# A change to a kernel

A Trainium2 kernel in raw Bass. Each change is traced through the code before it is run; then its result is given, and at the end why.

## The inputs

From the reference program:

~~~python
kernel_name = 'mk_decoder_postln_d1_seqx_r4_e4b050'
~~~

The reference program's inputs, by name, type and shape:

~~~text
x: float32 [16, 128, 256]
ctx_1024: float32 [16, 128, 256]
L0_attn_Wq: float32 [256, 1024]
L0_attn_Wkv: float32 [256, 2048]
L0_attn_Wo: float32 [1024, 256]
L0_attn_bo: float32 [256]
L0_xattn_igate_kernel: float32 [768, 4]
L0_xattn_igate_bias: float32 [4]
L0_xattn_fgate_kernel: float32 [768, 4]
L0_xattn_fgate_bias: float32 [4]
L0_xattn_rms_scale: float32 [64]
L0_ffn_gamma: float32 [256]
L0_ffn_beta: float32 [256]
L0_ffn_Wr: float32 [256, 8]
L0_ffn_br: float32 [8]
L0_ffn_W1: float32 [8, 256, 1024]
L0_ffn_b1: float32 [8, 1024]
L0_ffn_W2: float32 [8, 1024, 256]
L0_ffn_b2: float32 [8, 256]
~~~

## The kernel

This version passes the check below. Parts that the changes do not touch are left out, as marked.

~~~python
from contextlib import ExitStack
import concourse.bass as bass
from concourse import mybir
F32 = mybir.dt.float32
F32R = mybir.dt.float32r
I32 = mybir.dt.int32
U32 = mybir.dt.uint32
ALU = mybir.AluOpType
ACT = mybir.ActivationFunctionType
AX = mybir.AxisListType
P = 128
LN_EPS = 1e-5
# ... lines 13 to 16 left out
        self.eng, self.sem, self.base, self.k = eng, sem, 0, 0
    def start(self, base):
        self.base, self.k = base, 0
    def link(self, ins):
        self.k += 1
        ins.then_inc(self.sem, 1)
        self.eng.wait_ge(self.sem, self.base + self.k)
def decoder_layer(nc, x, ctx, wq, wkv, wo, bo, ig_w, ig_b, fg_w, fg_b, rms, gamma, beta,
                  wr, br, w1, b1, w2, b2, out):
    B, S, D = x.shape
    INNER = wq.shape[1]
    HD = 64
    NH = INNER // HD
    KC = D // P
    PAIRS = B // 2
    STEPS = 4
    IC = INNER // P
    SCALE = float(HD) ** -0.5
    XH = ig_w.shape[1]
    E, _, F = w1.shape
    FC = F // P
    QUADS = B // 4
    N_TILES = (2 * B * S + E + E * (P - 1)) // P
    MAX_E_TILES = B * S // P + 1
    REGION = MAX_E_TILES * P
    N_ROWS = (E + 1) * REGION
    assert S == P and D == 2 * P and NH == 16 and XH == 4 and XH * HD == D and N_TILES % 2 == 0
    es = ExitStack()
    with es:
        def sb(name, shape, dt=F32):
            return es.enter_context(nc.sbuf_tensor(name, shape, dt))
        def sem(name):
            return es.enter_context(nc.semaphore(name))
        ident = sb("ident", [P, P])
        xres = sb("xres", [P, B, D])
# ... lines 52 to 54 left out
        W_WORDS = KC * F + FC * D
        arena_at = nc.sbuf_base
        arena = sb("arena", [P, 4 * W_WORDS])
        RING = 3
        w_ring = over(0, arena_at, "w_ring", RING * 2 * W_WORDS)[:, :].rearrange("p (z n) -> p z n", z=RING)
        arena2_at = nc.sbuf_base
        arena2 = sb("arena2", [P, E * F])
        assert arena2_at == arena_at + 4 * 4 * W_WORDS and E * F == 2 * W_WORDS
        arena3_at = nc.sbuf_base
        arena3 = sb("arena3", [P, B * XH * (HD + 1)])
        hidT_hi = over(8 * F, arena3_at, "hidT_hi", 2 * F)[:, :].rearrange("p (z c t) -> p z c t", z=2, c=FC)
        work_at = nc.sbuf_base
        work = sb("work", [P, 3072])
# ... lines 68 to 73 left out
        w_raw = sb("w_raw", [P, W_WORDS])
# ... lines 75 to 78 left out
        wq_hi, wkv_hi, wo_hi = (
            over(4 * at, arena_at, name, n)[:, :].rearrange("p (c n) -> p c n", c=c)
            for at, name, n, c in ((0, "wq_hi", KC * INNER, KC), (KC * INNER, "wkv_hi", 2 * KC * INNER, KC),
# ... lines 82 to 86 left out
        off = [0]
        def carve(area, n):
            v = area[:, off[0]:off[0] + n]
            off[0] += n
            return v
        carve(arena, 3 * KC * INNER + IC * D)
        qT = carve(arena, IC * 2 * S).rearrange("p (c t) -> p c t", c=IC)
        kT = carve(arena, IC * 2 * S).rearrange("p (c t) -> p c t", c=IC)
        v_sb = carve(arena, 2 * INNER).rearrange("p (b n) -> p b n", b=2)
        pT = carve(arena, 8 * S)
        assert off[0] == 15360
        gdiff, cum = [carve(arena, 2 * S)[0:XH, :] for _ in range(2)]
        off[0] = 0
        xs = carve(arena2, 2 * D).rearrange("p (b d) -> p b d", b=2)
        xT2 = [sb(name, [P, KC, 2 * S], F32R) for name in ("xT2_hi", "xT2_lo")]
        xT_hi, xT_lo = ((over(4 * (off[0] + k * KC * 2 * S), arena2_at, name, KC * 2 * S)[:, :]
                         .rearrange("p (c t) -> p c t", c=KC), xT2[k]) for k, name in enumerate(("xT_hi", "xT_lo")))
        carve(arena2, 2 * KC * 2 * S)
        oT_hi, oT_lo = (over(4 * at, base, name, 2 * IC * S)[:, :].rearrange("p (b c t) -> p b c t", b=2, c=IC)
                        for at, base, name in ((off[0], arena2_at, "oT_hi"), (0, norms_at, "oT_lo")))
        carve(arena2, 2 * IC * S)
        probs = carve(arena2, 2 * 8 * S).rearrange("p (u n) -> p u n", u=2)
        yln = carve(arena2, 2 * D).rearrange("p (b d) -> p b d", b=2)
        bo_rep = carve(arena2, D)
        assert off[0] == 6400
        AUG = P + 2
        u = carve(arena2, 2 * KC * AUG).rearrange("p (n e) -> p n e", e=AUG)
        gmax, softp = [carve(arena2, 2 * S)[0:XH, :] for _ in range(2)]
        dec = work[:, 1024:2048].rearrange("p (b h t) -> p b h t", b=2, h=XH)
        x1T, ctxT = ((work[:, at:at + KC * 2 * S].rearrange("p (c t) -> p c t", c=KC), sb(name, [P, KC, 2 * S]))
                     for at, name in ((2048, "x1T2"), (2560, "ctxT2")))
        BH = B * XH
        off[0] = 2048
        gamma_rep = carve(norms, D)
        beta_rep = carve(norms, D)
        off[0] = 0
        xn_all = arena3[:, 0:B * D].rearrange("p (b d) -> p b d", b=B)
        off[0] = 0
        logit, ex, is_top, chosen, rank = (carve(work, 2 * E).rearrange("p (b e) -> p b e", e=E) for _ in range(5))
        hot, of_hot = (carve(work, 4 * E).rearrange("p (k b e) -> p k b e", k=2, e=E) for _ in range(2))
        top, tot, inv = (carve(work, 2) for _ in range(3))
        best = carve(work, 4).rearrange("p (k b) -> p k b", k=2)
        wide = carve(work, E * N_TILES)
        tile_f, first_f = (carve(work, N_TILES) for _ in range(2))
        n1, tiles_e, ends, apart = (carve(work, E) for _ in range(4))
        assert off[0] <= 1024
        b1_rep = nc.alloc_sbuf_tensor_at("b1_rep", [P, RING * F], F32, offset=wq_lo_at)[:, :]\
            .rearrange("p (z f) -> p z f", z=RING)
        off[0] = 0
        xg = [carve(work, D) for _ in range(2)]
        ysb = [carve(work, D) for _ in range(2)]
# ... lines 138 to 146 stand in the diff
        gws = sb("gws", [P, KC, GR])
        ib = sb("ib", [XH, 1])
        fb = sb("fb", [XH, 1])
        wr_sb = sb("wr_sb", [P, KC, E])
        br_rep = sb("br_rep", [P, E])
        rms_rep = sb("rms_rep", [P, HD])
        wgt = sb("wgt", [P, B, E])
# ... lines 154 to 165 left out
        mv4 = sb("mv4", [P, 4, 2])
        ve4 = sb("ve4", [P, 4])
        rstd4 = sb("rstd4", [P, 4])
        shift4 = sb("shift4", [P, 4])
        score = sb("score", [P, 2, B])
        slot = sb("slot", [P, 2, B], U32)
        zeros = sb("zeros", [P, D])
# ... lines 173 to 176 left out
        iotile = sb("iotile", [P, N_TILES])
        iorow = sb("iorow", [P, N_TILES])
        chosen_sum = sb("chosen_sum", [P, B + 1, E])
        tile_row = sb("tile_row", [P, N_TILES], I32)
        zslot_f = sb("zslot_f", [E, 1])
        zslot = sb("zslot", [E, 1], U32)
# ... lines 183 to 188 stand in the diff
        own_row = sb("own_row", [P, 2 * B])
        of_idx = zeros[:, :].rearrange("p (b e) -> p b e", e=E)
        tile_e = sb("tile_e", [P, N_TILES], I32)
        tile_end = sb("tile_end", [P, E], I32)
        off[0] = 0
        wgtT = carve(norms, B * S)[0:E, :]
        twice = tri[:, :]
        gmax_dram = nc.dram_tensor("gmax_dram", [PAIRS, XH, 2 * S], F32, kind="Internal").ap()
        xg_dram = nc.dram_tensor("xg_dram", [N_ROWS, D], F32, kind="Internal").ap()
        y_dram = nc.dram_tensor("y_dram", [N_TILES * P, D], F32, kind="Internal").ap()
# ... lines 199 to 205 left out
        banks = es.enter_context(nc.psum_tensor("bank", [P, 8 * 512], F32))
        bank = [banks[:, 512 * i:512 * (i + 1)] for i in range(8)]
        ps_ring = [*bank[0:6], bank[7]]
        ps_score = banks[:, 2 * 512:4 * 512]
        ps_pT = banks[:, 4 * 512:6 * 512]
        ps_oT = bank[6]
        ps_wo = bank[7]
        wgt_banks = (bank[0], bank[1], bank[2], bank[7])
# ... lines 214 to 239 left out
        var_ready = sem("var_ready")
        rstd_ready = sem("rstd_ready")
        x1_ready = sem("x1_ready")
        dve_step = sem("dve_step")
        stats_seen = sem("stats_seen")
        stored = sem("stored")
        zeros_ready = sem("zeros_ready")
        zeros_stored = sem("zeros_stored")
        aug_ready = sem("aug_ready")
        ctx_loaded = [sem(f"ctx_loaded{k}") for k in range(2)]
        gw_cleared = sem("gw_cleared")
        small_loaded = sem("small_loaded")
        gws_ready = sem("gws_ready")
        rms_ready = sem("rms_ready")
        gates_read = sem("gates_read")
# ... lines 255 to 264 left out
        pool_seen = sem("pool_seen")
# ... lines 266 to 285 left out
        w_split = sem("w_split")
# ... lines 287 to 289 left out
        hidT_split = sem("hidT_split")
        xgT_done = sem("xgT_done")
        hid_done = sem("hid_done")
        hid_biased = sem("hid_biased")
# ... lines 294 to 299 stand in the diff
        c_ready = sem("c_ready")
        csum_done = sem("csum_done")
        dterm_ready = sem("dterm_ready")
        wgtT_done = sem("wgtT_done")
        wgtT_copied = sem("wgtT_copied")
        part_done = sem("part_done")
        part_read = sem("part_read")
        out_ready = sem("out_ready")
# ... lines 308 to 310 left out
        y_stored = [sem(f"y_stored{k}") for k in range(2)]
        gathered = [sem(f"gathered{k}") for k in range(PAIRS)]
# ... lines 313 to 315 left out
        def fillers(i, s):
# ... lines 317 to 322 left out
            if s == 1:
                return (of("T", i - 2) + of("L", i - 3) + of("X", i - 1) + of("x", i + 1) + of("v", i, 1, 0),
# ... lines 325 to 331 left out
        DRAIN = [("w", Z, 1, 0), ("C", Z), ("w", Z, 1, 1), ("N", A), ("T", Y), ("L", A), ("X", Z), ("U", Y, 0), ("G", Z),
                 ("R", A), ("U", Y, 1), ("T", Z), ("B", Z), ("S", Z), ("U", Z, 0), ("U", Z, 1), ("N", Y), ("L", Y),
# ... lines 334 to 338 left out
        for at_end, units in ((False, FIRST + [un for i in range(PAIRS) for s in range(STEPS) for part in fillers(i, s)
# ... lines 340 to 352 left out
        def ring(un):
            return [ps_ring[k] for k, _ in place[un]]
# ... lines 355 to 361 left out
        def _(sp):
# ... lines 363 to 368 left out
            sp.dma_start(bo_rep[:, :], bo[None, :].broadcast_to([P, D])).then_inc(bo_loaded, 16)
            sp.dma_start(xres[:, :, :], x.rearrange("b s d -> s b d")).then_inc(x_loaded, 16)
# ... lines 371 to 379 left out
            sp.dma_start(br_rep[:, :], br[None, :].broadcast_to([P, E])).then_inc(small_loaded, 16)
            sp.dma_start(rms_rep[:, :], rms[None, :].broadcast_to([P, HD])).then_inc(small_loaded, 16)
            sp.dma_start(gamma_rep, gamma[None, :].broadcast_to([P, D])).then_inc(gamma_loaded, 16)
            sp.dma_start(beta_rep, beta[None, :].broadcast_to([P, D])).then_inc(gamma_loaded, 16)
            done(sp, ("x", 0))
            sp.dma_start(xs[:, :, :], x[2:4].rearrange("b s d -> s b d")).then_inc(xs_loaded, 16)
            sp.wait_ge(zeros_ready, 1)
            def clear_rows(k):
                sp.dma_start(xg_dram.rearrange("(p r) d -> p r d", p=P)[:, k * ZERO_ROWS:(k + 1) * ZERO_ROWS, :],
                             zeros[:, :].unsqueeze(1).broadcast_to([P, ZERO_ROWS, D])).then_inc(zeros_stored, 16)
            def spread_maxima(p):
                sp.wait_ge(gmax_ready, p + 1)
                sp.dma_start(gmax_dram[p], gmax).then_inc(gmax_stored, 16)
                sp.wait_ge(gmax_stored, 16 * (p + 1))
                if p > 0:
                    done(sp, ("U", p - 1, 1))
                for b in range(2):
                    sp.dma_start(dec[:, b, :, :],
                                 gmax_dram[p:p + 1, :, b * S:(b + 1) * S].broadcast_to([P, XH, S]))\
                        .then_inc(mrep_loaded[b], 16)
            for i in range(PAIRS):
                for s in range(STEPS):
                    if s == 1 and i + 2 < PAIRS:
                        done(sp, ("x", i + 1))
                        sp.dma_start(xs[:, :, :], x[2 * i + 4:2 * i + 6].rearrange("b s d -> s b d"))\
                            .then_inc(xs_loaded, 16)
                    if 1 <= STEPS * i + s <= E + 1:
                        done(sp, {0: ("q", i, 3), 1: ("v", i, 1, 1), 2: ("k", i + 1, 1), 3: ("k", i + 1, 2)}[s])
                        clear_rows(STEPS * i + s - 1)
                    if s == 2 and i >= 2:
                        done(sp, ("U", i - 2, 1))
                        for b in range(2):
                            sp.dma_start(ctx_aug[:, i % 2, b, :, 1:P + 1],
                                         ctx[2 * i + b].rearrange("s (c e) -> s c e", c=KC))\
                                .then_inc(ctx_loaded[i % 2], 16)
                    if s == 2 and i >= 1:
                        spread_maxima(i - 1)
            def row_of(j):
                at = sp.value_load(tile_row[0:1, bass.ds(j, 1)], min_val=0, max_val=N_ROWS - P)
                return bass.ds(at, P)
            sp.wait_ge(route_ready, 1)
            ahead = [row_of(j) for j in range(2)]
            sp.wait_ge(scattered, 16 * 2 * B)
            for j in range(2):
                sp.dma_start(xg[j], xg_dram[ahead[j], :]).then_inc(xg_loaded[j], 16)
            for j in range(2, 4):
                rows = row_of(j)
                sp.wait_ge(xgT_done, j - 1)
                sp.dma_start(xg[j - 2], xg_dram[rows, :]).then_inc(xg_loaded[j - 2], 16)
            def slots(j, par, more):
# ... lines 430 to 433 left out
                sp.wait_ge(y_copied, j + 1)
                sp.dma_start(y_dram[bass.ds(j * P, P), :], ysb[par]).then_inc(y_stored[par], 16)
            with sp.Fori(0, N_TILES // 2 - 2) as t:
                for par in range(2):
                    slots(2 * t + par, par, True)
            for j in range(N_TILES - 4, N_TILES):
                slots(j, j % 2, False)
            for q in range(QUADS):
                sp.wait_ge(out_ready, 2 * q + 2)
                sp.dma_start(out[4 * q:4 * q + 4].rearrange("b s d -> s b d"), xres[:, 4 * q:4 * q + 4, :])\
# ... lines 444 to 446 left out
        def _(pool):
            pool.memset(ident[:, :], 0.0).then_inc(ident_ready, 1)
            pool.memset(gw[:, :, :], 0.0).then_inc(gw_cleared, 1)
            for at in (0, P + 1):
                pool.memset(ctx_aug[:, :, :, :, at:at + 1], 1.0).then_inc(aug_ready, 1)
            pool.memset(neghalf[:, :], -0.5).then_inc(ident_ready, 1)
            pool.memset(zeros[:, :], 0.0).then_inc(zeros_ready, 1)
# ... lines 454 to 459 left out
            pool.tensor_tensor(wo_lo[:, :, :], wo_raw, wo_hi.bitcast(F32), ALU.subtract).then_inc(wo_split, 1)
            pool.wait_ge(wo_split, 1)
            for to, n, step_, base in ((em8, E, 1, -E), (first_row, E, REGION, 1), (iotile, N_TILES, 1, 0),
                                       (iorow, N_TILES, P, 0)):
# ... lines 464 to 471 left out
            def load_raw(e, part):
                if part == 0:
                    pool.dma_start(w_raw[:, 0:KC * F].rearrange("p (c f) -> p c f", c=KC),
                                   w1[e].rearrange("(c p) f -> p c f", p=P)).then_inc(w_loaded[0], 16)
                else:
                    pool.dma_start(w_raw[:, KC * F:].rearrange("p (c n) -> p c n", c=FC),
                                   w2[e].rearrange("(c p) n -> p c n", p=P)).then_inc(w_loaded[1], 16)
            def load_bias(e):
                if e > 0:
                    pool.wait_ge(b1_loaded, 16 * e)
                pool.dma_start(b1_rep[:, e % RING, :], b1[e:e + 1, :].broadcast_to([P, F])).then_inc(b1_loaded, 16)
            def load_after_first(part):
                pool.wait_ge(w_split, part + 1)
# ... lines 485 to 490 stand in the diff
                pool.wait_ge(w_split, 4)
                for part in range(2):
                    load_raw(2, part)
            def split(e, part):
                n = (512, D)[part]
                half = slice(part * W_WORDS, (part + 1) * W_WORDS)
                both = w_ring[:, e % RING, half].rearrange("p (g k n) -> p g k n", k=2, n=n)
                raw = w_raw[:, part * KC * F:(part + 1) * KC * F].rearrange("p (g n) -> p g n", n=n)
                pool.wait_ge(w_loaded[part], 16 * e + 16)
                pool.tensor_copy(both[:, :, 0, :], raw).then_inc(w_rounded, 1)
                pool.wait_ge(w_rounded, 2 * e + part + 1)
                pool.tensor_tensor(both[:, :, 1, :], raw, both[:, :, 0, :].bitcast(F32), ALU.subtract)\
                    .then_inc(w_split, 1)
                if e + 1 < E:
                    pool.wait_ge(w_split, 2 * e + part + 1)
# ... lines 506 to 519 left out
            def scale_xn(p):
                xn2 = xn_all[:, 2 * p:2 * p + 2, :]
                pool.wait_ge(xn_normed, p + 1)
                pool.tensor_tensor(xn2, xn2, gamma_rep.unsqueeze(1).broadcast_to([P, 2, D]), ALU.mult)\
                    .then_inc(xn_scaled, 1)
                pool.wait_ge(xn_scaled, p + 1)
                pool.tensor_tensor(xn2, xn2, beta_rep.unsqueeze(1).broadcast_to([P, 2, D]), ALU.add)\
                    .then_inc(xn_ready, 1)
            def rstd_of(n):
                pool.wait_ge(var4_ready, n + 1)
                pool.tensor_tensor(rstd4[:, :], ve4[:, :], neghalf[:, 0:4], ALU.pow).then_inc(rstd4_ready, 1)
            def scatter(p):
# ... lines 532 to 534 left out
                for b in range(2 * p, 2 * p + 2):
                    for k in range(2):
                        pool.indirect_dma_start(xg_dram, bass.IndirectOffsetOnAxis(ap=slot[:, k, b:b + 1], axis=0),
# ... lines 538 to 540 left out
            for i in range(PAIRS):
                for s in range(STEPS):
# ... lines 543 to 581 left out
                split(2, part)
            pool.wait_ge(route_ready, 1)
            for e in range(RING, E):
                pool.wait_ge(y_done, pool.value_load(tile_end[0:1, e - RING:e - RING + 1], min_val=1, max_val=N_TILES))
                pool.sem_inc(pool_seen, 1)
# ... lines 587 to 604 stand in the diff
        def _(pe):
            def three(out, l_hi, l_lo, r_hi, r_lo, start, stop):
                pe.matmul(out, l_hi, r_hi, start=start, stop=False)
                pe.matmul(out, l_hi, r_lo, start=False, stop=False)
                return pe.matmul(out, l_lo, r_hi, start=False, stop=stop)
            def unit(un):
# ... lines 611 to 638 left out
                elif kind in "XC":
                    if kind == "X":
# ... lines 641 to 643 left out
                    for c in range(KC):
                        for b in range(2):
                            src = xres[:, 2 * p + b, c * P:(c + 1) * P] if kind == "X" else \
                                ctx_aug[:, p % 2, b, c, 1:P + 1]
                            last = pe.transpose(dst[:, (2 * c + b) * P:(2 * c + b + 1) * P], src, ident[:, :])
                elif kind == "G":
# ... lines 650 to 652 left out
                    read(pe, ("X", p))
# ... lines 654 to 659 left out
                elif kind == "S":
                    pe.wait_ge(em_ready, p + 1)
                    for k, rows in enumerate((gdiff, cum)):
                        for b in range(2):
                            at = (2 * k + b) * XH
                            last = pe.transpose(dst[:, at:at + XH], rows[:, b * S:(b + 1) * S], ident[0:XH, 0:XH])
                elif kind == "T":
                    if p < Y:
                        pe.wait_ge(pT_copied, STEPS * (p + 2) + 1)
# ... lines 669 to 675 left out
                elif kind == "B":
                    pe.wait_ge(gmax_ready, p + 1)
                    for h in range(XH):
                        at = h % 2 * 2 * S
                        last = pe.matmul(ring(un)[h // 2][:, at:at + 2 * S], ident[0:XH, h:h + 1].broadcast_to([XH, P]),
                                         gmax, start=True, stop=True)
                elif kind == "U":
# ... lines 683 to 685 left out
                    for h in range(XH):
                        c, at = h // 2, h % 2 * (HD + 1)
                        last = pe.matmul(dst[:, c * AUG + at:c * AUG + at + HD + 1], dec[:, b, h, :],
                                         ctx_aug[:, p % 2, b, c, at:at + HD + 1], start=True, stop=True)
# ... lines 690 to 703 left out
                else:
# ... lines 705 to 710 left out
                    if p == PAIRS - 1:
                        last = pe.matmul(dst[:, 2 * E:3 * E], ones[:, :], chosen_sum[:, B, :], start=True, stop=True)
                last.then_inc(proj_done, 1)
            def scores(n):
                half, b = step(n % STEPS)
# ... lines 716 to 728 left out
            def out_proj(i, b, half):
                pe.wait_ge(oT_split, i * STEPS + 2 * half + b + 1)
# ... lines 731 to 759 left out
            def weighted_sums(n):
                half, b = step(n % STEPS)
                read(pe, ("v", n // STEPS, b, half))
# ... lines 763 to 776 left out
            for i in range(PAIRS):
                for s in range(STEPS):
                    n = STEPS * i + s
                    before, after = fillers(i, s)
                    if n + 1 < STEPS * PAIRS:
# ... lines 782 to 786 left out
            def fill(n):
                for _ in range(n):
                    pe.matmul(bank[6][:, 0:P], ident[:, :], ident[:, :], start=True, stop=True)
# ... lines 790 to 794 left out
            def slot_transposes(j, par):
                pe.wait_ge(xg_loaded[par], 8 * (j - par) + 16)
                for c in range(KC):
                    last = pe.transpose(bank[0][:, c * P:(c + 1) * P], xg[par][:, c * P:(c + 1) * P], ident[:, :])
                last.then_inc(xgT_done, 1)
            def hidden(j, par, half, e):
                if half == 0:
                    pe.wait_ge(xgT_split, j + 1)
                    pe.wait_ge(b1_loaded, 16 * e + 16)
                    pe.wait_ge(w_split, 2 * e + 1)
# ... lines 805 to 807 left out
                for c in range(KC):
                    f = 2 * (c * F + half * 512)
                    hi, lo = w_ring[:, z, f:f + 512], w_ring[:, z, f + 512:f + 1024]
                    pe.matmul(bank[1 + half][:, :], xgT_hi[:, par, c, :], hi, start=c == 0, stop=False)
                    pe.matmul(bank[1 + half][:, :], xgT_hi[:, par, c, :], lo, start=False, stop=False)
                    last = pe.matmul(bank[1 + half][:, :], xgT_lo[:, par, c, :], hi, start=False, stop=c == KC - 1)
                last.then_inc(hid_done, 1)
            def hidden_transposes(j, par):
                for half in range(2):
                    pe.wait_ge(hid_biased, 2 * j + half + 1)
                    for c in range(4):
                        f = (4 * half + c) * P
                        last = pe.transpose(bank[3 + half][:, c * P:(c + 1) * P], hid[par][:, f:f + P], ident[:, :])
                    last.then_inc(hidT_done, 1)
            def expert_of(j):
                return pe.value_load(tile_e[0:1, bass.ds(j, 1)], min_val=0, max_val=E - 1)
            def expert_out(j, par, e, look):
                z = e % RING
                y = bank[5 + par]
                found = None
                pe.wait_ge(w_split, 2 * e + 2)
                for half in range(2):
                    pe.wait_ge(hidT_split, 2 * j + half + 1)
                    for c in range(4 * half, 4 * half + 4):
                        f = 2 * KC * F + 2 * c * D
                        both = (hidT_hi[:, par, c, :], w_ring[:, z, f:f + 2 * D], y[:, 0:2 * D])
                        one = (hidT_lo[:, par, c, :], w_ring[:, z, f:f + D], y[:, 0:D])
                        for l, r, o in ((both, one) if c < FC - 1 else (one, both)):
                            last = pe.matmul(o, l, r, start=c == 0 and l is both[0], stop=c == FC - 1 and l is both[0])
                    if half == 0 and look:
                        found = expert_of(j + 2)
                last.then_inc(y_done, 1)
# ... lines 840 to 857 left out
            assert N_TILES % BODY == 0
            with pe.Fori(0, N_TILES // BODY - 1) as t:
# ... lines 860 to 863 left out
            e, e_next = expert_of(N_TILES - BODY), expert_of(N_TILES - BODY + 1)
            for j in range(N_TILES - BODY, N_TILES):
                found = tile(j, j % 2, min(2, N_TILES - 1 - j), e, e_next, j < N_TILES - 2)
                e, e_next = e_next, found
            for g in range(QUADS):
# ... lines 869 to 892 stand in the diff
            nc.scalar.preload_act_table_set("natural_log_exp_and_others")
            def copy_unit(un):
                kind, p, *a = un
                src = ring(un)[0]
# ... lines 897 to 909 left out
                elif kind in "XCN":
                    nc.scalar.copy({"X": x1T[p % 2], "C": ctxT[p % 2], "N": xnT[:, :, :]}[kind][:, :, :],
# ... lines 912 to 947 left out
            def decays(p, b):
# ... lines 949 to 951 left out
                else:
                    done(act, ("B", p))
                for h in range(XH):
                    at = b * XH + h
                    maxima = dec[:, b, h, :] if p < Z else \
                        ring(("B", p))[h // 2][:, (h % 2 * 2 + b) * S:(h % 2 * 2 + b + 1) * S]
                    last = nc.scalar.activation(dec[:, b, h, :], maxima, ACT.Exp, bias=gtok[:, p % 2, at:at + 1],
                                                scale=-1.0)
                last.then_inc(decay_done, 1)
            def round_early(e, part):
                n = (512, D)[part]
                both = w_ring[:, e, part * W_WORDS:(part + 1) * W_WORDS].rearrange("p (g k n) -> p g k n", k=2, n=n)
                act.wait_ge(w_loaded[part], 16 * e + 16)
                nc.scalar.copy(both[:, :, 0, :], w_raw[:, part * KC * F:(part + 1) * KC * F]
# ... lines 966 to 975 left out
            for i in range(PAIRS):
                for s in range(STEPS):
                    n = STEPS * i + s
# ... lines 979 to 986 left out
                    if n + 1 < STEPS * PAIRS:
# ... lines 988 to 994 left out
                    if n + 1 < STEPS * PAIRS:
# ... lines 996 to 1007 left out
            act.wait_ge(wo_done, B)
# ... lines 1009 to 1011 left out
            copy_unit(("X", Z))
# ... lines 1013 to 1020 left out
            act.sem_inc(ring_free[place[("B", Z)][0][0]], 1)
            act.sem_inc(ring_free[place[("B", Z)][1][0]], 1)
# ... lines 1023 to 1030 left out
            def round_xg(j, par):
                act.wait_ge(xgT_done, j + 1)
                nc.scalar.copy(xgT_hi[:, par, :, :], bank[0][:, 0:KC * P].rearrange("p (c t) -> p c t", c=KC))\
                    .then_inc(xgT_rounded, 1)
            def relu(j, par):
                for half in range(2):
                    act.wait_ge(hidT_done, 2 * j + half + 1)
                    nc.scalar.activation(hidT_hi[:, par, 4 * half:4 * half + 4, :],
                                         bank[3 + half][:, :].rearrange("p (c t) -> p c t", c=4), ACT.Relu)\
                        .then_inc(hidT_rounded, 1)
            done(act, ("R", PAIRS - 1))
            nc.scalar.activation(twice, ident[:, :], ACT.Copy, scale=2.0).then_inc(two_ready, 1)
            act.wait_ge(scattered, 16 * 2 * B)
            round_xg(0, 0)
            round_xg(1, 1)
            with act.Fori(0, N_TILES // 2 - 1) as t:
                for par in range(2):
                    relu(2 * t + par, par)
# ... lines 1049 to 1062 stand in the diff
        @block.vector
        def _(dve):
            chain = Chain(dve, dve_step)
            chain.start(0)
            def maxima(n):
                dve.wait_ge(scores_done, n + 1)
                nc.vector.tensor_reduce(negmx[:, n % 2, :], ps_score.rearrange("p (h t) -> p h t", h=8), AX.X, ALU.max,
                                        negate=True).then_inc(max_ready, 1)
            def weights_of(n):
# ... lines 1072 to 1074 left out
                nc.vector.tensor_tensor(p, p, rinv[:, n % 2, :].unsqueeze(2).broadcast_to([P, 8, S]), ALU.mult)\
                    .then_inc(probs_ready, 1)
            def rest_x(p):
                dve.wait_ge(x_rounded, p + 1)
                un = ("x", p)
                dve.tensor_tensor(xT_lo[p % 2][:, :, :], ring(un)[0].rearrange("p (c t) -> p c t", c=KC),
                                  xT_hi[p % 2][:, :, :].bitcast(F32), ALU.subtract).then_inc(ring_free[place[un][0][0]], 1)
            def rest_o(n):
                half, b = step(n % STEPS)
                dve.wait_ge(oT_rounded, n + 1)
                hi, lo = (t[:, b, 4 * half:4 * half + 4, :] for t in (oT_hi, oT_lo))
                dve.tensor_tensor(lo, ps_oT.rearrange("p (c t) -> p c t", c=4), hi.bitcast(F32), ALU.subtract)\
# ... lines 1087 to 1090 left out
            def moments(i):
                dve.wait_ge(wo_read, 2 * i + 2)
                for b in range(2):
                    last = nc.vector.tensor_tensor(yln[:, b, :], yln[:, b, :], xres[:, 2 * i + b, :], ALU.add)
# ... lines 1095 to 1102 left out
            def normalise(i):
                dve.wait_ge(rstd_ready, i + 1)
                for b in range(2):
                    last = nc.vector.tensor_scalar(xres[:, 2 * i + b, :], yln[:, b, :], mv[:, b, 0:1],
                                                   rstd[:, b:b + 1], ALU.subtract, ALU.mult)
                last.then_inc(x1_ready, 1)
            def read_gates(p):
# ... lines 1110 to 1116 left out
                dve.sem_inc(ring_free[place[un][0][0]], 1)
            def gate_sums(p):
                dve.wait_ge(lnf_done, p + 1)
                chain.link(dve.tensor_scalar(gmax, gmax, fb[:, 0:1], 0.0, ALU.add, ALU.min))
                for b in range(2):
                    t = slice(b * S, (b + 1) * S)
                    last = dve.tensor_tensor_scan(cum[:, t], gmax[:, t], softp[:, t], 0.0, ALU.add, ALU.subtract)
                chain.link(last)
                chain.link(dve.tensor_tensor(gdiff, gdiff, cum, ALU.subtract))
# ... lines 1126 to 1131 left out
            def weigh(p):
# ... lines 1133 to 1135 left out
                for odd in range(2):
                    to = dec[:, :, :, :].rearrange("p b (c z) t -> p b c z t", z=2)[:, :, :, odd, :]
                    dve.scalar_tensor_tensor(to, ring(un)[odd][:, :].rearrange("p (b c t) -> p b c t", b=2, c=2),
                                             float(HD) ** -0.5, to, ALU.mult, ALU.mult)\
                        .then_inc(ring_free[place[un][odd][0]], 1)
            u_v = u[:, :, 1:P + 1].rearrange("p n (z e) -> p n z e", z=2)
            def head_sums(p):
# ... lines 1143 to 1151 left out
                chain.link(dve.tensor_reduce(ssq[:, :], sq, AX.X, ALU.add))
                chain.link(dve.scalar_tensor_tensor(ssq[:, :], ssq[:, :], 1.0 / HD, rden[:, :], ALU.mult, ALU.mult))
                chain.link(dve.tensor_tensor(ssq[:, :], ssq[:, :], rden[:, :], ALU.mult))
                dve.tensor_scalar(ssq[:, :], ssq[:, :], RMS_EPS, None, ALU.add).then_inc(sumsq_ready, 1)
            def add_heads(p):
                h2 = xres[:, 2 * p:2 * p + 2, :]
                dve.wait_ge(rsq_ready, p + 1)
                chain.link(dve.tensor_tensor(rden[:, :], rden[:, :], rsq[:, :], ALU.mult))
                chain.link(dve.tensor_tensor(u_v, u_v, rden[:, :].rearrange("p (n z) -> p n z", z=2).unsqueeze(3)
                                             .broadcast_to([P, 4, 2, HD]), ALU.mult))
                chain.link(dve.tensor_tensor(u_v, u_v, rms_rep[:, :].unsqueeze(1).unsqueeze(1)
                                             .broadcast_to([P, 4, 2, HD]), ALU.mult))
                h4 = h2.rearrange("p b (c e) -> p (b c) e", c=KC)
                chain.link(dve.tensor_tensor(h4, h4, u[:, :, 1:P + 1], ALU.add))
                for b in range(2):
                    last = dve.bn_stats(stats2[:, b, :], xres[:, 2 * p + b, :])
# ... lines 1168 to 1173 left out
                chain.link(dve.tensor_tensor(rboth[:, :], rboth[:, :], mv2[:, :, 1], ALU.mult))
# ... lines 1175 to 1197 left out
            def logits_in(p):
# ... lines 1199 to 1204 left out
                dve.tensor_tensor(logit, logit, over_e(top), ALU.subtract).then_inc(route_exp_in, 1)
            def choose(p):
                pair = slice(2 * p, 2 * p + 2)
                dve.wait_ge(route_exp_out, p + 1)
                dve.tensor_reduce(tot, ex, AX.X, ALU.add).then_inc(tot_ready, 1)
# ... lines 1210 to 1241 left out
            def rest_early(e, part):
                n = (512, D)[part]
                both = w_ring[:, e, part * W_WORDS:(part + 1) * W_WORDS].rearrange("p (g k n) -> p g k n", k=2, n=n)
                dve.wait_ge(w_rounded, 2 * e + part + 1)
                dve.tensor_tensor(both[:, :, 1, :], w_raw[:, part * KC * F:(part + 1) * KC * F]
                                  .rearrange("p (g n) -> p g n", n=n), both[:, :, 0, :].bitcast(F32), ALU.subtract)\
                    .then_inc(w_split, 1)
# ... lines 1249 to 1251 left out
            for k, (hi, lo, raw) in enumerate(attn_w):
                dve.wait_ge(attn_rounded, k + 1)
                dve.tensor_tensor(lo, raw, hi.bitcast(F32), ALU.subtract).then_inc(attn_split, 1)
# ... lines 1255 to 1265 left out
            for i in range(PAIRS):
                for s in range(STEPS):
                    n = STEPS * i + s
                    if n > 0:
                        rest_o(n - 1)
                    if n + 1 < STEPS * PAIRS:
# ... lines 1272 to 1291 left out
                    if n + 1 < STEPS * PAIRS:
# ... lines 1293 to 1301 left out
            rest_o(STEPS * PAIRS - 1)
# ... lines 1303 to 1329 left out
            chain.link(dve.tensor_tensor(w_cnt, n1.unsqueeze(2).broadcast_to([P, E, MAX_E_TILES]),
                                         iorow[:, 0:MAX_E_TILES].unsqueeze(1).broadcast_to([P, E, MAX_E_TILES]),
                                         ALU.is_gt))
            chain.link(dve.tensor_reduce(tiles_e, w_cnt, AX.X, ALU.add))
            chain.link(dve.tensor_tensor_scan(ends, tiles_e, tiles_e, 0.0, ALU.add, ALU.max))
            w_tile = wide.rearrange("p (j e) -> p j e", e=E)
            chain.link(dve.tensor_tensor(w_tile, ends.unsqueeze(1).broadcast_to([P, N_TILES, E]),
                                         iotile[:, :].unsqueeze(2).broadcast_to([P, N_TILES, E]), ALU.is_le))
            chain.link(dve.tensor_reduce(tile_f, w_tile, AX.X, ALU.add))
            chain.link(dve.tensor_scalar(tile_e[:, :], tile_f, float(E - 1), None, ALU.min))
            chain.link(dve.tensor_copy(tile_end[:, :], ends))
            chain.link(dve.tensor_scalar(apart, tiles_e, -float(P), float(REGION), ALU.mult, ALU.add))
            chain.link(dve.tensor_tensor(w_tile, w_tile, apart.unsqueeze(1).broadcast_to([P, N_TILES, E]), ALU.mult))
            chain.link(dve.tensor_reduce(first_f, w_tile, AX.X, ALU.add))
            chain.link(dve.tensor_tensor(first_f, first_f, iorow[:, :], ALU.add))
            chain.link(dve.tensor_tensor(y_first[:, :], ends, tiles_e, ALU.subtract))
            dve.tensor_copy(tile_row[:, :], first_f).then_inc(route_ready, 1)
            def rows_of_y():
                chain.link(dve.tensor_scalar(y_first[:, :], y_first[:, :], float(P), None, ALU.mult))
                chain.link(dve.tensor_tensor(own[:, :], y_first[0:E, :], ident[0:E, 0:E], ALU.mult))
                chain.link(dve.tensor_reduce(zslot_f[:, :], own[:, :], AX.X, ALU.add))
                chain.link(dve.tensor_copy(zslot[:, :], zslot_f[:, :]))
                chain.link(dve.tensor_tensor(shift[:, :], y_first[:, :], first_row[:, :], ALU.subtract))
                chain.link(dve.tensor_scalar(shift[:, :], shift[:, :], 1.0, None, ALU.add))
                which = idx[:, :, :].rearrange("p k b -> p (k b)")
                wide_of = [P, 2 * B, E]
                chain.link(dve.tensor_tensor(of_idx, em8[:, :].unsqueeze(1).broadcast_to(wide_of),
                                             which.unsqueeze(2).broadcast_to(wide_of), ALU.is_equal))
                chain.link(dve.tensor_tensor(of_idx, of_idx, shift[:, :].unsqueeze(1).broadcast_to(wide_of), ALU.mult))
# ... lines 1359 to 1365 stand in the diff
                                  b1_rep[:, e % RING, half * 512:(half + 1) * 512], ALU.add).then_inc(hid_biased, 1)
            def rows_out(j, par):
                dve.wait_ge(y_done, j + 1)
                dve.wait_ge(y_stored[par], 8 * (j - par) + 16)
                dve.tensor_reduce(ysb[par], bank[5 + par][:, :].rearrange("p (k n) -> p n k", k=2), AX.X, ALU.add)\
                    .then_inc(y_copied, 1)
            def expert_of(j):
                return dve.value_load(tile_e[0:1, bass.ds(j, 1)], min_val=0, max_val=E - 1)
            dve.wait_ge(route_ready, 1)
            dve.wait_ge(scattered, 16 * 2 * B)
            for par in range(2):
                dve.sem_inc(y_stored[par], 16)
            def rest_xg(j, par):
                dve.wait_ge(xgT_rounded, j + 1)
                dve.tensor_tensor(xgT_lo[:, par, :, :], bank[0][:, 0:KC * P].rearrange("p (c t) -> p c t", c=KC),
                                  xgT_hi[:, par, :, :].bitcast(F32), ALU.subtract).then_inc(xgT_split, 1)
            def rest_hidden(j, par):
                for half in range(2):
# ... lines 1384 to 1386 left out
                    dve.scalar_tensor_tensor(lo, bank[3 + half][:, :], 0.0, hi.bitcast(F32), ALU.max, ALU.subtract)\
# ... lines 1388 to 1399 left out
            e0 = expert_of(0)
            for half in range(2):
                bias(0, 0, e0, half)
            rest_xg(1, 1)
# ... lines 1404 to 1410 stand in the diff
            dve.wait_ge(b2_loaded, 16)
            dve.tensor_tensor(dterm, yz, b2_sb, ALU.add).then_inc(c_ready, 1)
# ... lines 1413 to 1429 stand in the diff
                for b in range(4):
                    last = dve.bn_aggr(mv4[:, b, :], stats4[:, b, :])
                chain.link(last)
                dve.tensor_scalar(ve4[:, :], mv4[:, :, 1], LN_EPS, None, ALU.add).then_inc(var4_ready, 1)
# ... lines 1434 to 1443 stand in the diff
_OUTS = [((16, 128, 256), 'float32')]
def kernel(**inputs):
    import numpy as _np
    import concourse.bacc as _bacc
# ... lines 1448 to 1462 left out
~~~

## The check

Each version is built for the chip and then run in the instruction-level simulator with its race detector on. The run must end, and the outputs must be finite and agree with the reference within bounds. A version can fail by a data race, a semaphore race, a deadlock, NaN or inf, wrong values, a read of memory that it has not written, or a refusal by the build. The simulator fills memory that was never written with NaN and refuses most reads of bytes that still belong to an earlier tile.

## Change 1, to the kernel above

~~~diff
--- before.py
+++ after.py
@@ -138,9 +138,10 @@
         off[0] = 0
         hid = [carve(arena3, F) for _ in range(2)]
         off[0] = 0
-        y_all = carve(arena, 2 * B * D).rearrange("p (k b d) -> p k b d", k=2, b=B)
-        yz, b2_sb, dterm = [carve(arena, D)[0:E, :] for _ in range(3)]
-        zout = carve(arena, 4 * D).rearrange("p (b d) -> p b d", b=4)
+        y_all = carve(arena2, 2 * B * D).rearrange("p (k b d) -> p k b d", k=2, b=B)
+        off[0] = 0
+        yz, b2_sb, dterm = [carve(w_raw, D)[0:E, :] for _ in range(3)]
+        zout = carve(w_raw, 4 * D).rearrange("p (b d) -> p b d", b=4)
         ctx_aug = sb("ctx_aug", [P, 2, 2, KC, AUG])
         GR = 36
         gw = sb("gw", [P, 3 * KC, GR])
@@ -183,6 +184,8 @@
         idx = sb("idx", [P, 2, B])
         row_f = sb("row_f", [P, 2, B])
         y_row = sb("y_row", [P, 2, B], U32)
+        share, part_of = (sb(name, [P, 2, B]) for name in ("share", "part_of"))
+        stored_by = sb("stored_by", [P, 2], I32)
         y_first = sb("y_first", [P, E])
         shift = sb("shift", [P, E])
         own = sb("own", [E, E])
@@ -294,6 +297,9 @@
         hidT_done = sem("hidT_done")
         y_done = sem("y_done")
         y_rows_ready = sem("y_rows_ready")
+        low_gathered = sem("low_gathered")
+        low_weighed = sem("low_weighed")
+        low_added = sem("low_added")
         y_copied = sem("y_copied")
         z_gathered = sem("z_gathered")
         b2_loaded = sem("b2_loaded")
@@ -485,6 +491,7 @@
                 load_raw(1, part)
             def rest_of_second():
                 both = w_ring[:, 1, W_WORDS:2 * W_WORDS].rearrange("p (g k n) -> p g k n", k=2, n=D)
+                pool.wait_ge(y_rows_ready, 1)
                 pool.wait_ge(w_rounded, 4)
                 pool.tensor_tensor(both[:, :, 1, :], w_raw[:, KC * F:2 * KC * F].rearrange("p (g n) -> p g n", n=D),
                                    both[:, :, 0, :].bitcast(F32), ALU.subtract).then_inc(w_split, 1)
@@ -587,18 +594,31 @@
                 load_bias(e)
                 for part in range(2):
                     split(e, part)
-            pool.wait_ge(y_rows_ready, 1)
+            pool.wait_ge(w_split, 2 * E)
+            pool.dma_start(b2_sb, b2).then_inc(b2_loaded, 16)
+            for par in range(2):
+                pool.wait_ge(y_stored[par], pool.value_load(stored_by[0:1, par:par + 1], min_val=16,
+                                                            max_val=16 * (N_TILES // 2 + 1)))
+                pool.sem_inc(pool_seen, 1)
+            pool.indirect_dma_start(yz, None, y_dram, bass.IndirectOffsetOnAxis(ap=zslot[:, 0:1], axis=0))\
+                .then_inc(z_gathered, 16)
+            def gather(k, b, landed):
+                pool.indirect_dma_start(y_all[:, k, b, :], None, y_dram,
+                                        bass.IndirectOffsetOnAxis(ap=y_row[:, k, b:b + 1], axis=0)).then_inc(landed, 16)
+            for b in range(B):
+                gather(0, b, low_gathered)
+            pool.wait_ge(low_gathered, 16 * B)
+            low = y_all[:, 0, :, :]
+            pool.tensor_tensor(low, low, share[:, 0, :].unsqueeze(2).broadcast_to([P, B, D]), ALU.mult)\
+                .then_inc(low_weighed, 1)
+            pool.wait_ge(low_weighed, 1)
+            pool.tensor_tensor(low, low, xres[:, :, :], ALU.add).then_inc(low_added, 1)
             for par in range(2):
                 pool.wait_ge(y_stored[par], 16 * (N_TILES // 2 + 1))
-            pool.indirect_dma_start(yz, None, y_dram, bass.IndirectOffsetOnAxis(ap=zslot[:, 0:1], axis=0))\
-                .then_inc(z_gathered, 16)
             for b in range(B):
                 if b % 4 == 0 and b >= 8:
                     rstd_of(b // 4 - 2)
-                for k in range(2):
-                    pool.indirect_dma_start(y_all[:, k, b, :], None, y_dram,
-                                            bass.IndirectOffsetOnAxis(ap=y_row[:, k, b:b + 1], axis=0))\
-                        .then_inc(gathered[b // 2], 16)
+                gather(1, b, gathered[b // 2])
             for q in range(2, QUADS):
                 rstd_of(q)
         @block.tensor
@@ -869,24 +889,26 @@
                 for b in range(4):
                     last = pe.transpose(wgt_banks[g][0:E, b * S:(b + 1) * S], wgt[:, 4 * g + b, :], ident[:, :])
                 last.then_inc(wgtT_done, 1)
-            def input_twice(b):
-                pe.matmul(bank[3 + b % 4][:, 0:D], twice, xres[:, b, :], start=True, stop=False)
+            def part(b):
+                at = ((3, 4, 5, 6, 0, 1, 2, 7)[b // 2]) * 512 + b % 2 * D
+                return banks[:, at:at + D]
+            def twice_low(b):
+                pe.matmul(part(b), twice, y_all[:, 0, b, :], start=True, stop=False)
             def choices(b):
-                pe.matmul(bank[3 + b % 4][:, 0:D], wgtT[:, b * S:(b + 1) * S], yz, start=False, stop=True)\
-                    .then_inc(part_done, 1)
+                pe.matmul(part(b), wgtT[:, b * S:(b + 1) * S], yz, start=False, stop=True).then_inc(part_done, 1)
             pe.wait_ge(two_ready, 1)
-            pe.wait_ge(y_copied, N_TILES)
+            pe.wait_ge(low_added, 1)
             for b in range(4):
-                input_twice(b)
+                twice_low(b)
             pe.wait_ge(wgtT_copied, QUADS)
             pe.wait_ge(c_ready, 1)
             pe.matmul(bank[2][0:E, 0:D], ones[0:E, 0:E], dterm, start=True, stop=True).then_inc(csum_done, 1)
             pe.wait_ge(dterm_ready, 1)
             for b in range(4):
                 choices(b)
+            pe.wait_ge(y_copied, N_TILES)
             for b in range(4, B):
-                pe.wait_ge(part_read, b - 3)
-                input_twice(b)
+                twice_low(b)
                 choices(b)
         @block.scalar
         def _(act):
@@ -1049,14 +1071,12 @@
                     round_xg(2 * t + par + 2, par)
             relu(N_TILES - 2, 0)
             relu(N_TILES - 1, 1)
-            act.wait_ge(y_done, N_TILES)
-            act.dma_start(b2_sb, b2).then_inc(b2_loaded, 16)
             for g in range(QUADS):
                 act.wait_ge(wgtT_done, g + 1)
                 nc.scalar.copy(wgtT[:, 4 * g * S:4 * (g + 1) * S], wgt_banks[g][0:E, :]).then_inc(wgtT_copied, 1)
             for q in range(QUADS):
                 act.wait_ge(shift_ready, q + 1)
-                for b in (1, 3):
+                for b in range(1, 4):
                     last = nc.scalar.activation(xres[:, 4 * q + b, :], zout[:, b, :], ACT.Identity,
                                                 bias=shift4[:, b:b + 1], scale=rstd4[:, b:b + 1])
                 last.then_inc(out_ready, 1)
@@ -1359,7 +1379,23 @@
                 chain.link(dve.tensor_reduce(own_row[:, :], of_idx, AX.X, ALU.add))
                 chain.link(dve.tensor_tensor(own_row[:, :], own_row[:, :], row_f[:, :, :].rearrange("p k b -> p (k b)"),
                                              ALU.add))
-                dve.tensor_copy(y_row[:, :, :], own_row[:, :].rearrange("p (k b) -> p k b", k=2)).then_inc(y_rows_ready, 1)
+                both = own_row[:, :].rearrange("p (k b) -> p k b", k=2)
+                for k, op in ((0, ALU.min), (1, ALU.max)):
+                    dve.tensor_tensor(y_row[:, k, :], both[:, 0, :], both[:, 1, :], op)
+                    last = dve.tensor_tensor(part_of[:, k, :], both[:, k, :], both[:, 1 - k, :], ALU.is_lt)
+                chain.link(last)
+                chain.link(dve.scalar_tensor_tensor(part_of[:, :, :], score[:, :, :], 0.5, part_of[:, :, :],
+                                                    ALU.mult, ALU.mult))
+                chain.link(dve.tensor_tensor(share[:, 0, :], part_of[:, 0, :], part_of[:, 1, :], ALU.add))
+                chain.link(dve.scalar_tensor_tensor(part_of[:, :, :], part_of[:, :, :], -2.0, score[:, :, :],
+                                                    ALU.mult, ALU.add))
+                chain.link(dve.tensor_tensor(share[:, 1, :], part_of[:, 0, :], part_of[:, 1, :], ALU.add))
+                by = tile_f.rearrange("p (j z) -> p z j", z=2)
+                chain.link(dve.tensor_scalar(by, iotile[:, :].rearrange("p (j z) -> p z j", z=2), ends[:, E - 2:E - 1], 16.0,
+                                             ALU.is_le, ALU.mult))
+                chain.link(dve.tensor_reduce(n1[:, 0:2], by, AX.X, ALU.add))
+                dve.tensor_scalar(stored_by[:, :], n1[:, 0:2], 16.0, None, ALU.add).then_inc(y_rows_ready, 1)
+            rows_of_y()
             def bias(j, par, e, half):
                 dve.wait_ge(hid_done, 2 * j + half + 1)
                 dve.tensor_tensor(hid[par][:, half * 512:(half + 1) * 512], bank[1 + half][:, :],
@@ -1404,7 +1440,6 @@
             with dve.Fori(0, N_TILES // 2 - 1) as t:
                 tile(2 * t, 0, 2)
                 tile(2 * t + 1, 1, 2)
-            rows_of_y()
             tile(N_TILES - 2, 0, 1)
             tile(N_TILES - 1, 1, 0)
             dve.wait_ge(z_gathered, 16)
@@ -1413,17 +1448,17 @@
             dve.wait_ge(csum_done, 1)
             chain.link(dve.tensor_tensor(b2_sb, b2_sb, dterm, ALU.subtract))
             dve.tensor_tensor(yz, b2_sb, bank[2][0:E, 0:D], ALU.add).then_inc(dterm_ready, 1)
+            def part(b):
+                at = ((3, 4, 5, 6, 0, 1, 2, 7)[b // 2]) * 512 + b % 2 * D
+                return banks[:, at:at + D]
             for q in range(QUADS):
                 if q:
                     dve.wait_ge(out_ready, 2 * q)
                 for b in range(4 * q, 4 * q + 4):
                     z = zout[:, b % 4, :]
-                    dve.wait_ge(gathered[b // 2], 16 * 4)
-                    dve.wait_ge(part_done, b + 1)
-                    dve.scalar_tensor_tensor(z, y_all[:, 0, b, :], score[:, 0, b:b + 1],
-                                             bank[3 + b % 4][:, 0:D], ALU.mult, ALU.add).then_inc(part_read, 1)
-                    dve.wait_ge(part_read, b + 1)
-                    chain.link(dve.scalar_tensor_tensor(z, y_all[:, 1, b, :], score[:, 1, b:b + 1], z,
+                    dve.wait_ge(part_done, 2 * (b // 2) + 2)
+                    dve.wait_ge(gathered[b // 2], 16 * 2)
+                    chain.link(dve.scalar_tensor_tensor(z, y_all[:, 1, b, :], share[:, 1, b:b + 1], part(b),
                                                         ALU.mult, ALU.add))
                     last = dve.bn_stats(stats4[:, b % 4, :], z)
                 chain.link(last)
@@ -1434,10 +1469,8 @@
                 dve.wait_ge(rstd4_ready, q + 1)
                 dve.scalar_tensor_tensor(shift4[:, :], mv4[:, :, 0], -1.0, rstd4[:, :], ALU.mult, ALU.mult)\
                     .then_inc(shift_ready, 1)
-                for b in (0, 2):
-                    last = dve.tensor_scalar(xres[:, 4 * q + b, :], zout[:, b, :], mv4[:, b, 0:1], rstd4[:, b:b + 1],
-                                             ALU.subtract, ALU.mult)
-                last.then_inc(out_ready, 1)
+                dve.tensor_scalar(xres[:, 4 * q, :], zout[:, 0, :], mv4[:, 0, 0:1], rstd4[:, 0:1],
+                                  ALU.subtract, ALU.mult).then_inc(out_ready, 1)
 _INS = ['x', 'ctx_1024', 'L0_attn_Wq', 'L0_attn_Wkv', 'L0_attn_Wo', 'L0_attn_bo', 'L0_xattn_igate_kernel',
         'L0_xattn_igate_bias', 'L0_xattn_fgate_kernel', 'L0_xattn_fgate_bias', 'L0_xattn_rms_scale',
         'L0_ffn_gamma', 'L0_ffn_beta', 'L0_ffn_Wr', 'L0_ffn_br', 'L0_ffn_W1', 'L0_ffn_b1', 'L0_ffn_W2', 'L0_ffn_b2']
~~~

### Trace

1. Hunks in order.
   - `y_all` moves from `arena` to `arena2`. `yz, b2_sb, dterm, zout` move into `w_raw`.
   - New SBUF tensors `share`, `part_of` and `stored_by`, plus three semaphores.
   - `rest_of_second` gains `pool.wait_ge(y_rows_ready, 1)`.
   - The Pool tail now loads b2, waits on run-time counts of `y_stored`, gathers the lower rows, weighs them, adds `xres`, then gathers the upper rows.
   - PE: `part(b)` packs two 256-column outputs per bank in the order 3,4,5,6,0,1,2,7. `twice_low` replaces `input_twice`, and the `part_read` waits go.
   - ACT loses the b2 load and normalises b=1..3.
   - DVE: `rows_of_y` runs before the tiles and computes the shares and counts. The final sum becomes one op per b.

2. Sizes. B=16 and D=256. `of_idx` views 256 columns as 2B by E, so E=8. N_TILES = (4096+8+1016)/128 = 40. The hidden halves of 512 give F=1024, so W_WORDS=4096, `arena` is 16384 words and `arena2` 8192. `y_all` needs 2·16·256 = 8192 words, an exact fit. The `w_raw` carve is 7·256 = 1792 of 4096 words.

3. Does `y_all` destroy live weights? `w_ring` spans 6·4096 words, so ring slot 2 is exactly `arena2`; experts 2 and 5 use it. The low gathers wait for every store of tiles j ≤ ends[6]. A store follows `y_copied`, which follows `y_done`, so expert 5 has finished its matmuls. Pool's own writes to slot 2 are covered by `pool.wait_ge(w_split, 2 * E)`. That same wait frees `w_raw` before `pool.dma_start(b2_sb, b2)`.

4. Are the counts in `stored_by` right? `by` is 16·(j ≤ ends[6]), split by parity and summed, then 16 is added for the initial `dve.sem_inc(y_stored[par], 16)`. With ends[6]=34, even tiles 0..34 give 18, so the wait is 304; odd tiles 1..33 give 17, so 288. The lower of a token's two rows lies in an expert at or below 6, hence in a tile below 34. The last expert's `zslot` row is in tile 34, which the ≤ includes. Can a partial increment meet the wait? `rows_out` waits for 8·(j−par)+16 before tile j is copied, so one store per parity is in flight. The count is exact.

5. Arithmetic of the shares. `part_of[k]` is first 1 where row k is the lower, then 0.5·score there. Its sum, `share[0]`, is half the lower choice's score. Then −2·part + score leaves the score only on the upper choice, giving `share[1]`. PE doubles `low`, so 2·(x + 0.5·s·y) = 2x + s·y. This agrees with the old sum, provided the doubled term survives in PSUM.

6. Does the early `rows_of_y` collide in `work`? The carve puts `wide` at 154..474, `tile_f` at 474..514, `n1` at 554 and `ends` at 570. `xg[1]` is 256..512 and `ysb[0]` starts at 512. So `by`, written over `tile_f` after `route_ready`, shares words with SP's load of `xg[1]`, which waits on `route_ready` and `scattered`. The new `y_rows_ready` wait in `rest_of_second` orders this if the final scatter comes later on Pool. The call sites (lines 543 to 581) are left out, so this stays open. Whether that wait could also block something DVE needs is equally unseen.

7. PSUM hand-over without the `y_copied` wait for b<4. Banks 3 and 4 last held the hidden transposes, read by ACT and DVE. The last `expert_out` waits for `hidT_split` 80, which DVE raises after its reads and which follows ACT's rounding. Free. Banks 5 and 6 (b=4..7) come after `pe.wait_ge(y_copied, N_TILES)`. Banks 0, 1, 2 and 7 follow `wgtT_copied`, and bank 2's sum is read before `dterm_ready`. DVE waits for `part_done` 2·(b//2)+2, so both halves of a bank are written before it reads. No conflict here.

8. Accumulation inside a shared bank, first trips.
   - `twice_low(0)` writes bank 3 columns 0..255 with `start=True, stop=False`: bits there are set.
   - `twice_low(1)` writes bank 3 columns 256..511, again `start=True`. By the Trainium skill's PSUM page, a first matmul clears the written bits of the whole 2 KiB bank over the quadrants written, not just its own columns. So the bits of columns 0..255 are now clear, though the data stay.
   - `twice_low(2)` and `twice_low(3)` do the same in bank 4.
   - Only after `wgtT_copied`, `c_ready` and `dterm_ready` does `choices(0)` run with `start=False` on bank 3 columns 0..255. The bit is clear, so it overwrites. The doubled input plus the lower expert's share is lost for b=0. `choices(1)` finds its bits set and adds properly. `choices(2)` overwrites, `choices(3)` adds.

9. Does anything restore the bits in between? The only matmul between the loops goes to `bank[2][0:E, 0:D]`. Nothing touches banks 3 or 4. In the old version b=0..3 had banks 3, 4, 5 and 6 each, so the open groups never met.

10. Middle and last trips. For b=4, `twice_low(4)` then `choices(4)` completes in bank 5 before `twice_low(5)` clears bits; finished data are kept. b=14 and 15 in bank 7 likewise. Only b=0 and b=2 are damaged.

11. Effect. DVE adds `y_all[:, 1, b, :]` times `share[:, 1, b]` to a part holding only the choices product, and that sum is normalised. The values are finite, because the overwritten columns hold real products, but batches 0 and 2 lack 2x and one expert's output. After the layer norm that is an error of order one, with no hardware error raised.

12. Remaining places. `gathered` is now two DMAs per pair, and DVE waits for 32. `low_gathered` is waited at its full 256. `out_ready` still rises twice per quad, so `zout` reuse holds. `rstd_of(0)` at b=8 needs gathers 0..3, already issued. The moved chain links stay in static order on DVE.

13. Weighing. The cleared bits in banks 3 and 4 occur on every schedule. The `tile_f` against `xg[1]` overlap and the new Pool wait depend on unseen lines, and the wait's placement suggests that overlap was ordered on purpose. The forecast is a finished run whose batches 0 and 2 disagree with the reference.

Verdict before the run: it gives wrong values (chance of passing: 6 in 100).

### Result

The version failed with a data race.

~~~text
RaceCondition: Single-core race (core 0)
WRITE(work) without proper synchronization with prior op WRITE(work) that updates xg_loaded1 to 16, but this WRITE only waited on xg_loaded1 >= 0. The prior op is SDMA packets on HWDGE queue of SP (qSPDynamicHW) engines 0,1,2,3,4,5,6,7,8,9,10,11,12,13,14,15 (#70 on engine 0).
Prior Instruction I-208 :  SP DMACopy out=[dt.float32@work_set+256:[[3072, 128], [1, 256]], R64[SP_bcreg0_lo:SP_bcreg0_hi]] in=[dt.float32@xg_dram_set:R[SP_tmp_206][[256, 128], [1, 256]], R64[SP_bcreg0_lo:SP_bcreg0_hi]] queue=qSPDynamicHW mode=Copy oob_is_err=True cce_op=AluOpType.bypass single_packet=False ant_dge_precooked=True  update:S[xg_loaded1]+=16
Current Instruction I-9602 : DVE TensorScalarPtr wait:S[dve_step]>=398 out=[dt.float32@work_set+474:[[3072, 128], [1, 2], [2, 20]]] in=[dt.float32@iotile_set:[[40, 128], [1, 2], [2, 20]], dt.float32@work_set+576:[[3072, 128], [1, 1]], 16] op0=AluOpType.is_le reverse0=False op1=AluOpType.mult reverse1=False apply_transpose=False is_tensor_scalar_addr=False is_scalar_tensor_tensor=False is_tensor_tensor_scan=False negate_second_output=False  update:S[dve_step]++1
~~~

## Trying a fix

Step 6 found it: I-9602 writes `by` (`tile_f`) from `work` word 474; I-208 fills `xg[1]`, words 256 to 511. `zeros`, free once `own_row` is reduced, takes `by`. Step 8's cleared PSUM bits would remain, so banks 3 and 4 get one open group each.

~~~diff
--- before.py
+++ after.py
@@ -899,5 +899,5 @@
             pe.wait_ge(two_ready, 1)
             pe.wait_ge(low_added, 1)
-            for b in range(4):
+            for b in (0, 2):
                 twice_low(b)
             pe.wait_ge(wgtT_copied, QUADS)
@@ -906,4 +906,6 @@
             pe.wait_ge(dterm_ready, 1)
             for b in range(4):
+                if b % 2:
+                    twice_low(b)
                 choices(b)
             pe.wait_ge(y_copied, N_TILES)
@@ -1391,5 +1393,5 @@
                                                     ALU.mult, ALU.add))
                 chain.link(dve.tensor_tensor(share[:, 1, :], part_of[:, 0, :], part_of[:, 1, :], ALU.add))
-                by = tile_f.rearrange("p (j z) -> p z j", z=2)
+                by = zeros[:, 0:N_TILES].rearrange("p (j z) -> p z j", z=2)
                 chain.link(dve.tensor_scalar(by, iotile[:, :].rearrange("p (j z) -> p z j", z=2), ends[:, E - 2:E - 1], 16.0,
                                              ALU.is_le, ALU.mult))
~~~

`zeros` was already overwritten by `of_idx`, whose reduction is chain-linked, so `by` leaves `work` without a new wait. Each odd `twice_low` now starts after `choices` has finished its bank's even half, so cleared bits harm nothing. No count changes: `part_done` still rises in order of b. What remains is a later fault hidden by the early stop, such as the low gathers beside late stores to `y_dram`. Chance of passing: 77 in 100.

The patched version passed the check.

The run confirms the three hunks together; it did not run on a chip. `by` leaving `work` cures the race and adds no wait. The PE hunks, which no run tested alone, give up an overlap: `twice_low(1)` and `twice_low(3)` no longer run ahead of `wgtT_copied`, `c_ready` and `dterm_ready`. The printed code shows no other place to mend: `n1` and `ends` lie past `xg[1]`, in `ysb[0]`, which SP only reads. No printed line of DVE waits for `clear_rows` to finish reading `zeros`, so that `of_idx` and `by` may overwrite it this early rests on left-out lines; the passing run reported no race there.

## Why change 1 failed

DVE's write of `by` and SP's load of `xg[1]` share words 474 to 511 of `work`, and the message finds no wait that orders them; the Trainium skill's overview says that engines run in parallel and synchronise only through semaphores. Before the change, the printed `rows_of_y` lines wrote no word of `work`, and `route_ready` followed the last printed routing write there. A chip could be harmed: a late DVE write puts 0 or 16 into expert inputs, and a late DMA spoils the store counts. Not run.

The trace in hindsight. Step 6 had the pair and the extents, then parked them: "The new `y_rows_ready` wait in `rest_of_second` orders this if the final scatter comes later on Pool". No printed line places that scatter after the wait. The message settles it: I-208 is the prior op, so `scattered` was full before DVE wrote `by` and raised `y_rows_ready`, and the final scatter did not stand behind the wait. Step 13 went further and took "the wait's placement" as a sign of purpose, though the diff also takes the same wait out of the Pool tail, which reads what `rows_of_y` computes. No printed line of DVE waits on `xg_loaded`; taken alone, the printed lines give a race, so a data race belonged first in the forecast, ahead of step 13's finished run with wrong values.

Steps 8 to 11 name a second fault. By the skill's rule on `first_mm` it is sound: `twice_low(1)` would clear the bits that `choices(0)` needs. The failing run stopped at the race, so no run showed its effect. The patched version does not have it: of the groups in banks 3 and 4, the odd one opens after the even one has closed. The sizes in steps 2 and 6 recount correctly.

To carry over. When added code writes scratch after the semaphore that releases that area to a DMA or to another engine, compare the carve offsets with the words that the other side touches, and look for a chain of waits, direct or through other engines, that orders the two. An order that hangs on an unseen position is unproven, and a forecast should not lean on it.
